# A change to a kernel

A Trainium2 kernel in raw Bass. Each change is traced through the code before it is run; then its result is given, and at the end why.

## The inputs

From the reference program:

~~~python
kernel_name = 'mk_xattn_ffn_d1_seqx_r2_d04c1f'
~~~

The reference program's inputs, by name, type and shape:

~~~text
x: float32 [8, 512, 512]
ctx_1024: float32 [8, 77, 512]
mask_BxSxS2_bk1: bool [8, 512, 77]
L0_xattn_W_merge: float32 [512, 512]
L0_xattn_b_merge: float32 [512]
L0_ffn_sim_matrix: float32 [512, 16]
L0_ffn_gates: float32 [16]
L0_ffn_q_proj: float32 [16, 512, 64]
L0_ffn_k_proj: float32 [16, 512, 64]
L0_ffn_v_proj: float32 [16, 512, 64]
L0_ffn_o_proj: float32 [16, 64, 512]
~~~

## The kernel

This version passes the check below. Parts that the changes do not touch are left out, as marked.

~~~python
from contextlib import ExitStack
import concourse.bass as bass
from concourse import mybir
ALU = mybir.AluOpType
ACT = mybir.ActivationFunctionType
AX = mybir.AxisListType
F32 = mybir.dt.float32
F32R = mybir.dt.float32r
U8 = mybir.dt.uint8
P = 128
NEG_INF = -1.0e9
CAUSAL_FILL = -1.0e30
LN_EPS = 1e-5
NORM_FLOOR = 1e-12
HEAD_SCALE = 0.125
LEAD = 16
QK_T_AT = {12: 0, 16: 1, 28: 2, 0: 3}
SCORES_AT = {16: 0, 18: 1, 29: 2, 2: 3}
GATES_AT = {17: 0, 19: 1, 30: 2, 3: 3}
PROBS_T_AT = {18: 0, 20: 1, 31: 2, 4: 3}
GATES_T_AT = {21: 0, 5: 1}
VALUES_AT = {22: 0, 6: 1}
MIX_AT = {23: (0, 0), 24: (0, 1), 25: (0, 2), 26: (0, 3),
          7: (1, 0), 8: (1, 1), 9: (1, 2), 10: (1, 3)}
PROJECT_AT = {27: [(0, 0)], 28: [(0, 1)], 30: [(1, 0), (1, 1)],
              11: [(2, 0)], 12: [(2, 1)], 14: [(3, 0), (3, 1)]}
Y_AT = {29: 0, 31: 1, 13: 2, 15: 3}
STATS_SLOT, NORM_SLOT, H_T_SLOT, LOGITS_SLOT = 0, 1, 3, 4
LOGITS_T_SLOT = 5
class Seq:
    def __init__(self):
        self.base, self.k, self.static = 0, 0, 0
    def step(self):
        self.k += 1
        return self.base + self.k
    def now(self):
        return self.base + self.k
    def bank(self):
        return (self.static + self.k - 1) % 2
    def enter(self, turn, per):
        assert per % 2 == 0
        self.first = self.base + self.k
        self.base, self.static, self.k = self.first + per * turn, self.first, 0
    def leave(self, per, turns):
        assert self.k == per, (self.k, per)
        self.base = self.static = self.first + per * turns
        self.k = 0
def products(a, b):
    return ((a[0], b[0]), (a[0], b[1]), (a[1], b[0]))
def cross_attention_then_experts_kernel(nc, x, ctx_in, mask, merge_t, bias, sim, gates, w_qkv, w_o, out):
    B, S, D = x.shape
    C = ctx_in.shape[1]
    E = sim.shape[1]
    DH = w_qkv.shape[2] // E // 3
    TILES = S // P
    KC = D // P
    Q3 = 3 * DH
    PAIRS = E // 2
    SLOTS = TILES * PAIRS
    OC = E * DH // P
    HALF = OC // 2
    CP = C + 1
    CE = CP + CP % 2
    assert TILES == 4 and KC == 4 and PAIRS == 8 and DH == 64 and SLOTS == 32 and B == 8
    W_COLS = w_qkv.shape[1] * w_qkv.shape[2]
    W_PIECE = W_COLS // B
    x2_dram = nc.dram_tensor("x2_scratch", (B, S, D), F32, kind="Internal").ap()
    whole = ExitStack()
    with whole:
        def alloc(stack):
            def sb(name, shape, dt=F32):
                return stack.enter_context(nc.sbuf_tensor(name, shape, dt))
            def ps(name):
                return stack.enter_context(nc.psum_tensor(name, [P, 512], F32))
            def sem(name):
                return stack.enter_context(nc.semaphore(name))
            def pair(name, shape):
                return (sb(name + "_hi", shape, F32R), sb(name + "_lo", shape, F32R))
            return sb, ps, sem, pair
# ... lines 80 to 92 left out
        first = ExitStack()
        with first:
            sb, ps, sem, pair = alloc(first)
            X = [sb(f"X{p}", [P, TILES, D]) for p in range(2)]
            XR = [sb(f"XR{p}", [P, TILES, D]) for p in range(2)]
            CTX = [sb(f"CTX{p}", [C, D]) for p in range(2)]
            ctx = [pair(f"ctx{p}", [CP, D]) for p in range(2)]
            MASK = [sb(f"MASK{p}", [P, TILES, C], U8) for p in range(2)]
# ... lines 101 to 105 left out
            fill = sb("fill", [P, TILES, C])
# ... lines 107 to 110 left out
            G = pair("G", [CP, D])
# ... lines 112 to 186 left out
            dve_own = sem("dve_own")
            def steps(eng, step, own=None, per=0):
                step(0, 0, True, True, False, False)
                step(1, 1, True, True, True, False)
# ... lines 191 to 201 left out
            def turns(i, p):
                return i // 2 + 1 if isinstance(i, int) else (i - p) // 2 + 1
            FREE = 2
            def from_batch(i, least):
                return not isinstance(i, int) or i >= least
            with nc.Block() as block:
                @block.sync
                def _(sp):
                    def tiles_of(dram, i):
                        return dram[bass.ds(i, 1)].rearrange("b (t p) d -> p (b t) d", p=P)
# ... lines 212 to 254 left out
                def _(pool):
# ... lines 256 to 259 left out
                    pool.affine_select(out=ident[:], in_=ones_f[:], compare_op=ALU.is_equal, fill=0.0, base=0,
                                       pattern=[[-1, P]], channel_multiplier=1).then_inc(pool_init, 1)
                    pool.memset(causal_f[:], 0.0).then_inc(pool_init, 1)
                    pool.wait_ge(pool_init, 5)
                    pool.affine_select(out=causal_f[:], in_=causal_f[:], compare_op=ALU.is_ge, fill=CAUSAL_FILL,
                                       base=0, pattern=[[-1, P]], channel_multiplier=1).then_inc(pool_init, 1)
                    pool.iota(rev[:], pattern=[[-1, E]], base=E, channel_multiplier=0,
                              allow_small_or_imprecise_dtypes=True).then_inc(pool_init, 1)
                    def power(m, p):
                        pool.wait_ge(var_ready, m + 1)
                        pool.tensor_tensor(row_scale[p][:], var_in[:], neg_half[:], ALU.pow).then_inc(scale_ready, 1)
                    def masks(i, p):
                        pool.tensor_scalar(keep[:], MASK[p][:], -1.0, 1.0, ALU.mult, ALU.add)
                        pool.tensor_scalar(fill[:], MASK[p][:], NEG_INF, None, ALU.mult).then_inc(mask_ready, 1)
                    def step(i, p, score, ahead, back, tail):
                        if score:
# ... lines 276 to 303 left out
                    def split_x(i, c):
                        act.wait_ge(xT_moved, KC * i + c + 1)
                        if from_batch(i, 1) or c >= 2:
                            act.wait_ge(xT_used, KC * i + c - 1)
                        act.activation(xT[c % 2][0][:], psXT[c % 2][:], ACT.Copy).then_inc(xT_hi, 1)
                    def split_ahead(m):
                        act.wait_ge(ctxT_moved, m + 1)
                        if from_batch(m, 1):
                            act.wait_ge(xT_used, KC * m)
                        act.activation(ctxT[0][:, :, 0:C], psCT_v[:, :, 0:C], ACT.Copy).then_inc(ctxT_hi, 1)
                        split_x(m, 0)
                        split_x(m, 1)
                    def centre(m, p):
                        act.wait_ge(ld_ctx[p], 16 * turns(m, p))
                        if from_batch(m, 1):
                            act.wait_ge(ctxT_moved, m)
                        act.activation(ctx_centred[:], CTX[p][:], ACT.Copy, scale=-1.0 / D, accum_out=ctx_mean[:, 0:1]
                                       ).then_inc(ctx_summed, 1)
                        act.wait_ge(ctx_summed, m + 1)
                        act.activation(ctx_centred[:], CTX[p][:], ACT.Identity, bias=ctx_mean[:, 0:1]
                                       ).then_inc(centred, 1)
# ... lines 325 to 391 left out
                def _(dve):
                    own = Seq()
                    def link(ins):
                        ins.then_inc(dve_own, 1)
                        dve.wait_ge(dve_own, own.step())
                    def lo(dst, src, hi, signal):
                        dve.tensor_tensor(dst, src, hi.bitcast(F32), ALU.subtract).then_inc(signal, 1)
                    def row_stats(m, p):
                        dve.wait_ge(ld_x[p], 16 * turns(m, p))
                        for t in range(TILES):
                            dve.bn_stats(stats[:, t, :], X[p][:, t, :])
                        dve.drain()
                        for t in range(TILES):
                            last = dve.bn_aggr(mv[:, t, :], stats[:, t, :])
                        link(last)
                        if from_batch(m, 1):
                            dve.wait_ge(scale_ready, m)
                        dve.tensor_scalar(var_in[:], mv[:, :, 1], LN_EPS, float(D), ALU.add, ALU.mult
                                          ).then_inc(var_ready, 1)
                    def split_x(i, c):
                        dve.wait_ge(xT_hi, KC * i + c + 1)
                        lo(xT[c % 2][1][:], psXT[c % 2][:], xT[c % 2][0][:], xT_lo)
                    def split_ahead(m):
                        dve.wait_ge(ctxT_hi, m + 1)
                        lo(ctxT[1][:, :, 0:C], psCT_v[:, :, 0:C], ctxT[0][:, :, 0:C], ctxT_lo)
                        split_x(m, 0)
                        split_x(m, 1)
                    def mask_scores(i, p):
# ... lines 420 to 429 left out
                        dve.wait_ge(scores_read, i + 1)
                        link(dve.tensor_tensor(scores[:], scores[:], fill[:], ALU.add))
                        dve.tensor_reduce(neg_max[:], scores[:], AX.X, ALU.max, negate=True).then_inc(max_ready, 1)
                    def add_residual(i, p, t):
                        dve.wait_ge(x2_summed, TILES * (i - 2) + t + 1)
                        dve.wait_ge(resid_kept, i - 1)
                        dve.tensor_tensor(XR[p][:, t, :], psX2[t % 2][:], XR[p][:, t, :], ALU.add
                                          ).then_inc(x2_added, 1)
                    def step(i, p, score, ahead, back, tail):
# ... lines 439 to 450 left out
                        if isinstance(i, int) and i == 0:
                            dve.wait_ge(ld_sim, 16)
                            dve.tensor_tensor(sim_sq[:], sim_f[:], sim_f[:], ALU.mult).then_inc(dve_init, 1)
                            dve.wait_ge(sim_summed, 1)
                            dve.tensor_scalar(sim_ss[:], psG[:, 0:E], NORM_FLOOR ** 2, None, ALU.max
                                              ).then_inc(sim_summed, 1)
                        if ahead:
# ... lines 458 to 465 left out
                        if isinstance(i, int) and i == B - 2:
                            link(dve.tensor_scalar(gate_e[:], gate_e[:], 1.0, None, ALU.add))
                            link(dve.reciprocal(gate_e[:], gate_e[:]))
                            dve.tensor_scalar(neg_sig[:], gate_e[:], -1.0, None, ALU.mult).then_inc(const_ready, 1)
                            dve.wait_ge(sim_normed, 1)
                            for c in range(KC):
# ... lines 472 to 488 left out
                def _(pe):
                    def move_ctx(m):
                        pe.wait_ge(centred, m + 1)
                        if from_batch(m, 1):
                            pe.wait_ge(ctxT_lo, m)
                        for c in range(KC):
                            last = pe.transpose(psCT_v[:, c, 0:C], ctx_centred[:, c * P:(c + 1) * P],
                                                ident[0:C, 0:C])
                        last.then_inc(ctxT_moved, 1)
                    def move_x(m, p, c):
                        if c == 0:
                            pe.wait_ge(ld_x[p], 16 * turns(m, p))
                        if from_batch(m, 1) or c >= 2:
                            pe.wait_ge(xT_lo, KC * m + c - 1)
                        for t in range(TILES):
                            last = pe.transpose(psXT[c % 2][:, t * P:(t + 1) * P], X[p][:, t, c * P:(c + 1) * P],
                                                ident[:])
                        last.then_inc(xT_moved, 1)
                    def sum_scores(i, c):
                        pe.wait_ge(xT_lo, KC * i + c + 1)
                        if c == 0:
                            pe.wait_ge(ctxT_lo, i + 1)
                            if from_batch(i, 1):
                                pe.wait_ge(scoresT_out, i)
                        for n, (a, b) in enumerate(products(ctxT, xT[c % 2])):
                            last = pe.matmul(psST[0:CE, :], a[:, c, :], b[:],
                                             start=(c == 0 and n == 0), stop=(c == KC - 1 and n == 2))
                        last.then_inc(xT_used, 1)
                    def sum_x2(i, p, t):
                        if t == 0:
                            pe.wait_ge(G_lo, i - 1)
                            pe.wait_ge(ctx_lo, i - 1)
                        pe.wait_ge(x2_added, FREE + TILES * (i - 2) + t - 1)
                        for k, (a, b) in enumerate(products(ctx[p], G)):
                            last = pe.matmul(psX2[t % 2][:], a[:, t * P:(t + 1) * P], b[:],
                                             start=(k == 0), stop=(k == 2))
                        last.then_inc(x2_summed, 1)
                    def step(i, p, score, ahead, back, tail):
# ... lines 527 to 550 left out
                        if back:
                            pe.wait_ge(att_lo, i)
                            if isinstance(i, int) and i == 1:
                                pe.wait_ge(merge_lo, 1)
                                pe.wait_ge(bias_placed, 32)
                                pe.wait_ge(sim_summed, 2)
                            else:
                                pe.wait_ge(G_lo, i - 1)
                            for t in range(TILES):
# ... lines 560 to 580 left out
        experts_block(nc, whole, alloc, x2_dram, w_o, out, Wqkv, simn, ident, ident_r, causal_r, rev, neg_sig,
                      neg_half, const_ready, X2, x2_in, st_x2, (B, S, D, E, DH, TILES, KC, Q3, PAIRS, SLOTS, OC, HALF))
def experts_block(nc, whole, alloc, x2_dram, w_o, out, Wqkv, simn, ident, ident_r, causal_r, rev, neg_sig,
                  neg_half, const_ready, X2, x2_in, st_x2, sizes):
    B, S, D, E, DH, TILES, KC, Q3, PAIRS, SLOTS, OC, HALF = sizes
    N_TILES = B * TILES
    PW = 2 * Q3
    GK = 32 + E
    sb, ps, sem, pair = alloc(whole)
    Wo = pair("Wo", [P, OC, D])
    H = sb("H", [P, D])
    hT = [pair(f"hT{p}", [P, D]) for p in range(2)]
    acc = [sb(f"acc{k}", [P, Q3]) for k in range(2)]
    nat = [sb(f"nat{p}", [P, Q3]) for p in range(2)]
    qkT = pair("qkT", [DH, 2, S])
    V = pair("V", [P, TILES, 2, DH])
    probs = [sb(f"probs{p}", [P, S]) for p in range(2)]
    probsT = [pair(f"probsT{h}", [P, (4 * h + 3) * P]) for h in range(2)]
    attT = [sb(f"attT{h}", [P, 2 * P]) for h in range(2)]
    gates_q = sb("gates_q", [P, (TILES + 1) * 64])
    gatesT = sb("gatesT", [GK, S], F32R)
    spread = sb("spread", [GK, OC, P], F32R)
    mixed_f = [sb(f"mixed_f{p}", [P, 2, 2 * P]) for p in range(2)]
    mixedT = pair("mixedT", [P, OC, 2 * P])
    resid = [sb(f"resid{p}", [P, D]) for p in range(2)]
    RW = sb("RW", [P, TILES, E])
# ... lines 607 to 630 left out
    wo_hi, wo_lo = sem("wo_hi"), sem("wo_lo")
# ... lines 632 to 638 left out
    moved_lo = sem("moved_lo")
    logits_moved, logitT_zero = sem("logits_moved"), sem("logitT_zero")
    qkv_summed = sem("qkv_summed")
    expert_added = sem("expert_added")
    nat_ready = sem("nat_ready")
    v_hi, v_lo = sem("v_hi"), sem("v_lo")
    scored = sem("scored")
    neg_max_ready = sem("neg_max_ready")
    exp_done = sem("b_exp_done")
    valued = sem("valued")
    inv_made = sem("inv_made")
    gates_divided = sem("gates_divided")
    attT_out = sem("attT_out")
    mix_hi, mix_lo = sem("mix_hi"), sem("mix_lo")
    spread_made = sem("spread_made")
    projected = sem("projected")
    y_ready = sem("y_ready")
    gate_in_ready, gate_exp_ready = sem("gate_in_ready"), sem("gate_exp_ready")
    rw_ready = sem("rw_ready")
    own2 = sem("own2")
    MOVES, HIS = 26, 18
    WO_EVERY = 2
    LOOP = B - 3
    def bodies(eng, body, seqs):
        body(0, True, False, True)
        body(1, True, True, True)
        with eng.Fori(0, LOOP) as n:
            for s, per in seqs:
                s.enter(n, per)
            body(n + 2, True, True, True)
            for s, per in seqs:
                s.leave(per, LOOP)
        body(B - 1, True, True, False)
        body(B, False, True, False)
    def job_lists(k, b, qkv, lead, last_prep):
        j, g = divmod(k, PAIRS)
        prepare = qkv and (last_prep or j < TILES - 1)
        own = k >= LEAD
        return j, g, prepare, (qkv if own else lead), (b if own else b - 1)
    def tile_copies(k, qkv, lead):
        if k in QK_T_AT and (lead if k == 0 else qkv):
            return QK_T_AT[k]
        return None
    def place(i):
        return slice((1 - i % 2) * P, (2 - i % 2) * P)
    def keys_of(half, i):
        blocks = 2 * (i - i % 2) + 3
        return half[:].rearrange("p (s l) -> p s l", l=P)[:, 1 - i % 2:blocks:2, :]
    def y_bank(i, qkv):
        return psO if qkv or i < TILES - 1 else psQ[0]
    def v_twice(i):
        return nat[i % 2][:, 2 * DH:Q3].unsqueeze(1).broadcast_to([P, 2, DH])
    with nc.Block() as block:
        @block.sync
        def _(sp):
            for p in range(2):
                sp.wait_ge(st_x2[p], 16 * B)
            def load_wo(n):
                if n >= 2:
                    sp.wait_ge(wo_lo, n - 1)
                sp.dma_start(mixed_f[n % 2][:].rearrange("p a l -> p (a l)"), w_o[:, n, :]).then_inc(ld_wo[n % 2], 16)
            def row(dram, b, t):
                return dram.rearrange("b (t p) d -> (b t) p d", p=P)[bass.ds(TILES * b + t, 1)].rearrange(
                    "a p d -> p (a d)")
            def store_y(b, i):
                sp.wait_ge(y_ready, TILES * b + i + 1)
                sp.dma_start(row(out, b, i), resid[i % 2][:]).then_inc(y_out[i % 2], 16)
            def load_resid(b, i):
                if not isinstance(b, int) or TILES * b + i >= 2:
                    sp.wait_ge(y_out[i % 2], 16 * (2 * b + i // 2))
                sp.dma_start(resid[i % 2][:], row(x2_dram, b, i)).then_inc(res_in[i % 2], 16)
            def body(b, qkv, lead, prep):
                for j in range(TILES):
                    if qkv and (prep or j < TILES - 1):
                        sp.wait_ge(h_ready, TILES * b + j + 1)
                        sp.dma_start(X2[:], row(x2_dram, b, j + 1)).then_inc(x2_in, 16)
                    if not lead and j < 2:
                        for n in range(OC // 2):
                            load_wo(j * OC // 2 + n)
                    if lead and j == 0:
                        load_resid(b - 1, 2)
                        load_resid(b - 1, 3)
                    if lead and j == 1:
                        store_y(b - 1, 2)
                        store_y(b - 1, 3)
                    if qkv and j == 2:
                        load_resid(b, 0)
                        load_resid(b, 1)
                    if qkv and j == 3:
                        store_y(b, 0)
                        store_y(b, 1)
            bodies(sp, body, [])
            for p in range(2):
                sp.wait_ge(y_out[p], 16 * (N_TILES // 2))
        @block.gpsimd
        def _(pool):
            def powers(t, p):
                pool.wait_ge(stats_ready, t + 1)
                pool.tensor_tensor(pow_tmp[:, 0:1], mv[:, 1:2], eps[:], ALU.add)
                pool.tensor_scalar(pow_tmp[:, 1:2], mv[:, 1:2], float(D), None, ALU.mult)
                pool.drain()
                pool.tensor_tensor(pow_out[p][:, 0:1], pow_tmp[:, 0:1], neg_half[:, 0:1], ALU.pow
                                   ).then_inc(pow_done, 1)
                pool.drain()
                for _ in range(2):
                    pool.tensor_tensor(pow_tmp[:, 1:2], pow_tmp[:, 1:2], pow_out[p][:, 0:1], ALU.mult)
                    pool.drain()
                pool.tensor_scalar(pow_tmp[:, 1:2], pow_tmp[:, 1:2], NORM_FLOOR ** 2, None, ALU.max)
                pool.drain()
                pool.tensor_tensor(pow_out[p][:, 1:2], pow_tmp[:, 1:2], neg_half[:, 0:1], ALU.pow
                                   ).then_inc(norm_done, 1)
            pool.memset(eps[:], LN_EPS).then_inc(eps_made, 1)
            pool.wait_ge(eps_made, 1)
            pool.memset(gates_q[:], 0.0).then_inc(spread_made, 1)
            pool.memset(logitT[:], 0.0).then_inc(logitT_zero, 1)
            powers(0, 0)
            done = 1
            for p in range(2):
                pool.memset(probs[p][:], 0.0).then_inc(spread_made, 1)
                done += 1
            pool.wait_ge(spread_made, done)
            for sign, base in (None, None), (1, 0), (-1, DH - 1):
                for p in range(2):
                    for row in (0, 32):
                        rows = probs[p][row:row + E, :].rearrange("k (c m) -> k c m", m=P)
                        if sign is None:
                            pool.memset(rows, 1.0).then_inc(spread_made, 1)
                        else:
                            shift = sign * 2 * DH * p * OC // 2
                            pool.affine_select(out=rows, in_=rows, compare_op=ALU.is_ge, fill=0.0, base=base + shift,
                                               pattern=[[sign * 2 * DH, OC // 2], [sign, P]],
                                               channel_multiplier=-sign * DH).then_inc(spread_made, 1)
                        done += 1
                pool.wait_ge(spread_made, done)
            for p in range(2):
                pool.tensor_copy(spread[:, p * OC // 2:(p + 1) * OC // 2, :],
                                 probs[p][0:GK, :].rearrange("k (c m) -> k c m", m=P)).then_inc(spread_made, 1)
            def body(b, qkv, lead, prep):
                for k in range(SLOTS):
                    j, g, prepare, attn, ab = job_lists(k, b, qkv, lead, prep)
                    t = TILES * b + j
                    if prepare and g == STATS_SLOT:
                        powers(t + 1, (j + 1) % 2)
                    if not lead and k % WO_EVERY == 0 and k < WO_EVERY * OC:
                        n = k // WO_EVERY
                        pool.wait_ge(wo_hi, n + 1)
                        pool.tensor_tensor(Wo[1][:, n, :], mixed_f[n % 2][:].rearrange("p a l -> p (a l)"),
                                           Wo[0][:, n, :].bitcast(F32), ALU.subtract).then_inc(wo_lo, 1)
                    if attn and k in GATES_AT:
                        i = GATES_AT[k]
                        a = TILES * ab + i
                        pool.wait_ge(inv_made, a + 1)
                        pool.wait_ge(rw_ready, a + 1)
                        twice = gates_q[:, i * 64:(i + 1) * 64].rearrange("p (r e) -> p r e", r=2)[:, :, 0:E]
                        rw = RW[:, i, :].unsqueeze(1).broadcast_to([P, 2, E])
                        inv = p_inv[i % 2][:].unsqueeze(2).broadcast_to([P, 2, E])
                        pool.tensor_tensor(twice, rw, inv, ALU.mult).then_inc(gates_divided, 1)
                    if attn and k in MIX_AT:
                        h, u = MIX_AT[k]
                        pool.wait_ge(mix_hi, 2 * TILES * ab + 4 * h + u + 1)
                        pair_of = slice(2 * u, 2 * u + 2)
                        pool.tensor_tensor(mixedT[1][:, pair_of, :], mixed_f[u % 2][:],
                                           mixedT[0][:, pair_of, :].bitcast(F32), ALU.subtract).then_inc(mix_lo, 1)
            bodies(pool, body, [])
        @block.scalar
        def _(act):
            moves = Seq()
            def copy_h(t, p):
                if not isinstance(t, int) or t >= 2:
                    act.wait_ge(qkv_summed, PAIRS * (t - 1))
                act.wait_ge(moved, moves.step())
                act.activation(hT[p][0][:], psT[moves.bank()][:], ACT.Copy).then_inc(moved_hi, 1)
            def gate(t):
                act.wait_ge(gate_in_ready, t + 1)
                act.activation(gate_exp[:], gate_in[:], ACT.Exp).then_inc(gate_exp_ready, 1)
            def copy_logits():
                act.wait_ge(moved, moves.step())
                act.activation(logitT[0:2 * E, :], psT[moves.bank()][0:2 * E, 0:P], ACT.Copy).then_inc(moved_hi, 1)
            copy_h(0, 0)
            act.wait_ge(logitT_zero, 1)
            copy_logits()
            gate(0)
            def body(b, qkv, lead, prep):
                for k in range(SLOTS):
                    j, g, prepare, attn, ab = job_lists(k, b, qkv, lead, prep)
                    t = TILES * b + j
                    if prepare and g == H_T_SLOT:
                        copy_h(t + 1, (j + 1) % 2)
                    if not lead and k % WO_EVERY == 0 and k < WO_EVERY * OC:
                        n = k // WO_EVERY
                        act.wait_ge(ld_wo[n % 2], 16 * (n // 2 + 1))
                        act.activation(Wo[0][:, n, :], mixed_f[n % 2][:].rearrange("p a l -> p (a l)"), ACT.Copy
                                       ).then_inc(wo_hi, 1)
                    if attn and k in PROBS_T_AT:
                        i = PROBS_T_AT[k]
                        n = moves.step()
                        act.wait_ge(moved, n)
                        if not isinstance(ab, int) or ab >= 1:
                            act.wait_ge(valued, 2 * (ab - 1) + i // 2 + 1)
                        act.activation(keys_of(probsT[i // 2][0], i),
                                       psT[moves.bank()][:, 0:(i + 1) * P].rearrange("p (s l) -> p s l", l=P),
                                       ACT.Copy).then_inc(moved_hi, 1)
                    i = tile_copies(k, qkv, lead)
                    if i is not None:
                        bt = b - 1 if k == 0 else b
                        n = moves.step()
                        act.wait_ge(moved, n)
                        if not isinstance(b, int) or bt >= 1:
                            act.wait_ge(scored, TILES * bt)
                            act.wait_ge(valued, 2 * bt)
                        src = psT[moves.bank()][0:DH, 0:2 * P].rearrange("p (a s) -> p a s", a=2)
                        act.activation(qkT[0][:, :, i * P:(i + 1) * P], src, ACT.Copy).then_inc(moved_hi, 1)
                        act.activation(V[0][:, i, :, :], v_twice(i), ACT.Copy).then_inc(v_hi, 1)
                    if attn and k in GATES_T_AT:
                        h = GATES_T_AT[k]
                        n = moves.step()
                        act.wait_ge(moved, n)
                        act.activation(gatesT[:, h * 2 * P:(h + 1) * 2 * P], psT[moves.bank()][0:GK, 0:2 * P], ACT.Copy
                                       ).then_inc(moved_hi, 1)
                    if attn and k in MIX_AT:
                        h, u = MIX_AT[k]
                        act.wait_ge(moved_lo, moves.step())
                        if h == 1:
                            act.wait_ge(projected, 8 * ab + 3 + u // 2)
                        elif not isinstance(ab, int) or ab >= 1:
                            act.wait_ge(projected, 8 * (ab - 1) + 7 + u // 2)
                        act.activation(mixedT[0][:, 2 * u:2 * u + 2, :], mixed_f[u % 2][:], ACT.Copy
                                       ).then_inc(mix_hi, 1)
                    if prepare and g == LOGITS_SLOT:
                        copy_logits()
                    if attn and k in SCORES_AT:
                        i = SCORES_AT[k]
                        act.wait_ge(neg_max_ready, TILES * ab + i + 1)
                        if isinstance(ab, int) and ab == 0 and i < 2:
                            act.wait_ge(spread_made, 17)
                        act.activation(probs[i % 2][:, 0:(i + 1) * P], psM[:, 0:(i + 1) * P], ACT.Exp,
                                       bias=neg_mx[i % 2][:, 1:2], scale=HEAD_SCALE,
                                       accum_out=p_sum[i % 2][:]).then_inc(exp_done, 1)
                    if attn and k in VALUES_AT:
                        h = VALUES_AT[k]
                        act.wait_ge(valued, 2 * ab + h + 1)
                        act.activation(attT[h][:], psM[:, 0:2 * P], ACT.Copy).then_inc(attT_out, 1)
                    if prepare and g == LOGITS_SLOT + 2:
                        gate(t + 1)
            bodies(act, body, [(moves, MOVES)])
        @block.vector
        def _(dve):
            own, moves, his = Seq(), Seq(), Seq()
            def link(ins):
                ins.then_inc(own2, 1)
                dve.wait_ge(own2, own.step())
            def lo(dst, cols, dst_hi, view=None):
                moves.step()
                bank = psT[moves.bank()]
                src = bank[:, cols] if view is None else view(bank)
                dve.wait_ge(moved_hi, his.step())
                dve.tensor_tensor(dst, src, dst_hi.bitcast(F32), ALU.subtract).then_inc(moved_lo, 1)
            def row_stats(t):
                dve.wait_ge(x2_in, 16 * (t + 1))
                dve.bn_stats(stats[:], X2[:])
                dve.drain()
                dve.bn_aggr(mv[:], stats[:]).then_inc(stats_ready, 1)
            def normalise(t, p):
                dve.wait_ge(pow_done, t + 1)
                dve.tensor_scalar(H[:], X2[:], mv[:, 0:1], pow_out[p][:, 0:1], ALU.subtract, ALU.mult
                                  ).then_inc(h_ready, 1)
            def read_logits(t, p):
                dve.wait_ge(logits_moved, t + 1)
                dve.wait_ge(norm_done, t + 1)
                n = moves.step()
                his.step()
                bank = psT[moves.bank()]
                link(dve.scalar_tensor_tensor(out=logit_lo[:], in0=bank[:, P + E:P + 2 * E],
                                              scalar=pow_out[p][:, 1:2], in1=neg_sig[:], op0=ALU.mult, op1=ALU.add))
                dve.scalar_tensor_tensor(out=logit[:], in0=bank[:, P:P + E], scalar=pow_out[p][:, 1:2],
                                         in1=logit_lo[:], op0=ALU.mult, op1=ALU.add).then_inc(moved_lo, 1)
                dve.wait_ge(moved_lo, n)
            def gates_1():
                link(dve.tensor_reduce(g1[:, 0:1], logit[:], AX.X, ALU.max))
                link(dve.scalar_tensor_tensor(out=rank[:], in0=logit[:], scalar=g1[:, 0:1], in1=rev[:],
                                              op0=ALU.is_equal, op1=ALU.mult))
                link(dve.tensor_reduce(g1[:, 1:2], rank[:], AX.X, ALU.max))
                link(dve.tensor_scalar(pick1[:], rev[:], g1[:, 1:2], None, ALU.is_equal))
                link(dve.scalar_tensor_tensor(out=other[:], in0=pick1[:], scalar=CAUSAL_FILL, in1=logit[:],
                                              op0=ALU.mult, op1=ALU.add))
                link(dve.tensor_reduce(g1[:, 2:3], other[:], AX.X, ALU.max))
            def gates_2(t, p):
                link(dve.scalar_tensor_tensor(out=rank[:], in0=other[:], scalar=g1[:, 2:3], in1=rev[:],
                                              op0=ALU.is_equal, op1=ALU.mult))
                link(dve.tensor_reduce(g1[:, 3:4], rank[:], AX.X, ALU.max))
                dve.tensor_scalar(active[:], logit[:], 0.0, None, ALU.is_gt)
                dve.tensor_scalar(g1[:, 4:5], g1[:, 0:1], 0.0, None, ALU.is_le)
                dve.tensor_scalar(g1[:, 5:6], g1[:, 0:1], -1.0, 0.0, ALU.mult, ALU.min)
                link(dve.scalar_tensor_tensor(out=picks[:], in0=rev[:], scalar=g1[:, 3:4], in1=pick1[:],
                                              op0=ALU.is_equal, op1=ALU.add))
                dve.tensor_scalar(gate_in[:], logit[:], 0.0, g1[:, 5:6], ALU.max, ALU.add).then_inc(gate_in_ready, 1)
                link(dve.scalar_tensor_tensor(out=chosen[:], in0=picks[:], scalar=g1[:, 4:5], in1=active[:],
                                              op0=ALU.mult, op1=ALU.add))
            def gates_3(t, j):
                dve.wait_ge(gate_exp_ready, t + 1)
                link(dve.tensor_tensor(chosen[:], chosen[:], gate_exp[:], ALU.mult))
                link(dve.tensor_reduce(g1[:, 6:7], chosen[:], AX.X, ALU.add))
                link(dve.reciprocal(g1[:, 7:8], g1[:, 6:7]))
                if not isinstance(t, int) or t >= TILES:
                    dve.wait_ge(gates_divided, t - TILES + 1)
                dve.tensor_scalar(RW[:, j, :], chosen[:], g1[:, 7:8], None, ALU.mult).then_inc(rw_ready, 1)
            row_stats(0)
            normalise(0, 0)
# ... lines 947 to 950 left out
            gates_3(0, 0)
            def body(b, qkv, lead, prep):
                for k in range(SLOTS):
                    j, g, prepare, attn, ab = job_lists(k, b, qkv, lead, prep)
                    t = TILES * b + j
                    tp = j % 2
                    if qkv:
# ... lines 958 to 960 left out
                        for e in range(2):
                            src = psQ[g % 4][:, e * Q3:(e + 1) * Q3]
                            w = RW[:, j, 2 * g + e:2 * g + e + 1]
                            if g == 0:
                                dve.tensor_scalar(acc[e][:], src, w, None, ALU.mult).then_inc(expert_added, 1)
                            else:
                                dve.wait_ge(expert_added, 2 * (SLOTS * b + k) + e - 1)
                                dve.scalar_tensor_tensor(out=acc[e][:], in0=src, scalar=w, in1=acc[e][:],
                                                         op0=ALU.mult, op1=ALU.add).then_inc(expert_added, 1)
                    if qkv and g == PAIRS - 1:
                        dve.wait_ge(expert_added, 2 * (SLOTS * b + k + 1))
                        dve.tensor_tensor(nat[tp][:], acc[0][:], acc[1][:], ALU.add).then_inc(nat_ready, 1)
                    if attn and k in Y_AT:
                        i = Y_AT[k]
                        a = TILES * ab + i
                        dve.wait_ge(projected, 2 * a + 2)
                        dve.wait_ge(res_in[i % 2], 16 * (2 * ab + i // 2 + 1))
                        dve.tensor_tensor(resid[i % 2][:], y_bank(i, qkv)[:], resid[i % 2][:], ALU.add).then_inc(y_ready, 1)
                    if attn and k in SCORES_AT:
                        i = SCORES_AT[k]
                        dve.wait_ge(scored, TILES * ab + i + 1)
                        link(dve.tensor_reduce(neg_mx[i % 2][:, 0:1], psM[:, 0:(i + 1) * P], AX.X, ALU.max,
                                               negate=True))
                        dve.tensor_scalar(neg_mx[i % 2][:, 1:2], neg_mx[i % 2][:, 0:1], HEAD_SCALE, None, ALU.mult
                                          ).then_inc(neg_max_ready, 1)
                    if prepare and g == LOGITS_T_SLOT:
# ... lines 987 to 989 left out
                    if attn and k in PROBS_T_AT:
                        i = PROBS_T_AT[k]
                        lo(keys_of(probsT[i // 2][1], i), None, keys_of(probsT[i // 2][0], i),
                           lambda bank: bank[:, 0:(i + 1) * P].rearrange("p (s l) -> p s l", l=P))
                    n = tile_copies(k, qkv, lead)
                    if n is not None:
                        bt = b - 1 if k == 0 else b
                        lo(qkT[1][:, :, n * P:(n + 1) * P], None, qkT[0][:, :, n * P:(n + 1) * P],
                           lambda bank: bank[0:DH, 0:2 * P].rearrange("p (a s) -> p a s", a=2))
                        dve.wait_ge(v_hi, TILES * bt + n + 1)
                        dve.tensor_tensor(V[1][:, n, :, :], v_twice(n), V[0][:, n, :, :].bitcast(F32),
                                          ALU.subtract).then_inc(v_lo, 1)
                    if attn and k in GATES_T_AT:
                        h = GATES_T_AT[k]
                        where = (slice(32, GK), slice(h * 2 * P, (h + 1) * 2 * P))
                        lo(gatesT[where], None, gatesT[where], lambda bank: bank[32:GK, 0:2 * P])
                    if attn and k in MIX_AT:
                        h, u = MIX_AT[k]
                        m = 8 * ab + 4 * h + u + 1
                        dve.wait_ge(moved, moves.step())
                        dve.wait_ge(attT_out, 2 * ab + h + 1)
                        if not isinstance(b, int) or m > 2:
                            dve.wait_ge(mix_lo, m - 2)
                        else:
                            dve.wait_ge(wo_lo, OC)
                        dve.tensor_tensor(mixed_f[u % 2][:],
                                          psT[moves.bank()][:].rearrange("p (c l) -> p c l", c=2),
# ... lines 1017 to 1020 left out
                    if attn and k in GATES_AT:
                        i = GATES_AT[k]
                        a = TILES * ab + i
                        dve.wait_ge(exp_done, a + 1)
                        if not isinstance(b, int) or a >= 2:
                            dve.wait_ge(gates_divided, a - 1)
                        dve.reciprocal(p_inv[i % 2][:], p_sum[i % 2][:]).then_inc(inv_made, 1)
# ... lines 1028 to 1037 left out
        def _(pe):
            moves, his = Seq(), Seq()
            def next_bank(ready, value, has_high=True):
                n = moves.step()
                if has_high:
                    his.step()
                if not isinstance(n, int) or n >= 3:
                    pe.wait_ge(moved_lo, n - 2)
                pe.wait_ge(ready, value)
                return psT[moves.bank()]
            def move_h(t):
                bank = next_bank(h_ready, t + 1)
                for c in range(KC):
                    last = pe.transpose(bank[:, c * P:(c + 1) * P], H[:, c * P:(c + 1) * P], ident[:])
                last.then_inc(moved, 1)
            def sum_logits(p, h_moved):
                bank = next_bank(moved_lo, h_moved)
                order = [(0, c) for c in range(KC - 1)] + [(1, c) for c in range(KC)] + [(0, KC - 1)]
                for n, (part, c) in enumerate(order):
                    rows = (2 - part) * E
                    last = pe.matmul(bank[0:rows, 0:P], simn[:, c, 0:2 - part, :].rearrange("p r e -> p (r e)"),
                                     hT[p][part][:, c * P:(c + 1) * P], start=(n == 0), stop=(n == len(order) - 1),
                                     skip_group_check=True)
                last.then_inc(moved, 1)
                return bank, his.now()
            def move_logits(bank, job):
                pe.wait_ge(moved_hi, job)
                pe.transpose(bank[:, P:2 * P], logitT[:], ident[:]).then_inc(logits_moved, 1)
# ... lines 1066 to 1068 left out
            def body(b, qkv, lead, prep):
                qk_moved = {}
                h_moved = logits = None
                probs_moved, gates_in_place = {}, {}
                for k in range(SLOTS):
                    j, g, prepare, attn, ab = job_lists(k, b, qkv, lead, prep)
                    t = TILES * b + j
                    tp = j % 2
                    if qkv:
                        n = SLOTS * b + k
                        if not isinstance(b, int) or n >= 4:
                            pe.wait_ge(expert_added, 2 * (n - 3))
                        for c in range(KC):
# ... lines 1082 to 1085 left out
                        last.then_inc(qkv_summed, 1)
                    if k == 0 and not lead:
                        move_logits(*first_logits)
                    if prepare and g == H_T_SLOT:
# ... lines 1090 to 1093 left out
                    if attn and k in PROBS_T_AT:
                        i = PROBS_T_AT[k]
                        bank = next_bank(exp_done, TILES * ab + i + 1)
                        for s in range(i + 1):
                            last = pe.transpose(bank[:, s * P:(s + 1) * P], probs[i % 2][:, s * P:(s + 1) * P],
                                                ident[:])
                        last.then_inc(moved, 1)
                        probs_moved[i] = moves.now()
                    i = tile_copies(k, qkv, lead)
                    if i is not None:
                        bank = next_bank(nat_ready, TILES * (b - 1 if k == 0 else b) + i + 1)
                        for s in range(2):
                            last = pe.transpose(bank[:, s * P:(s + 1) * P], nat[i % 2][:, s * DH:s * DH + P],
                                                ident[:])
                        last.then_inc(moved, 1)
                        qk_moved[i] = moves.now()
                    if attn and k in GATES_T_AT:
                        h = GATES_T_AT[k]
                        bank = next_bank(gates_divided, TILES * ab + 2 * h + 2)
                        for s in range(2):
                            last = pe.transpose(bank[:, place(s)], gates_q[:, (2 * h + s) * 64:(2 * h + s + 2) * 64],
                                                ident[:])
                        last.then_inc(moved, 1)
                        gates_in_place[h] = moves.now()
                    if attn and k in MIX_AT:
                        h, u = MIX_AT[k]
                        if isinstance(ab, int) and ab == 0 and (h, u) == (0, 0):
                            pe.wait_ge(spread_made, 17)
                        bank = next_bank(moved_lo, gates_in_place[h], has_high=False)
                        for s in range(2):
                            last = pe.matmul(bank[:, s * 2 * P:(s + 1) * 2 * P], spread[:, 2 * u + s, :],
                                             gatesT[:, h * 2 * P:(h + 1) * 2 * P], start=True, stop=True)
                        last.then_inc(moved, 1)
                    if attn and k in SCORES_AT:
                        i = SCORES_AT[k]
                        if i % 2 == 1:
                            pe.wait_ge(exp_done, TILES * ab + i)
                        elif i == 2:
                            pe.wait_ge(attT_out, 2 * ab + 1)
                        elif not isinstance(ab, int) or ab >= 1:
                            pe.wait_ge(attT_out, 2 * ab)
                        pe.wait_ge(moved_lo, qk_moved[i])
                        cols = slice(0, (i + 1) * P)
                        for n, (q, kk) in enumerate(products(qkT, qkT)):
                            last = pe.matmul(psM[:, cols], q[:, 0, i * P:(i + 1) * P], kk[:, 1, cols],
                                             start=(n == 0), stop=(n == 2), skip_group_check=True)
                            if n == 0:
                                pe.matmul(psM[:, i * P:(i + 1) * P], ident_r[:], causal_r[:], start=False,
                                          stop=False, skip_group_check=True)
                        last.then_inc(scored, 1)
                    if attn and k in VALUES_AT:
# ... lines 1145 to 1151 left out
                        for m, (s, n) in enumerate(order):
                            cols = slice(0, P if s == last_keys else 2 * P)
                            v, x = products(V, probsT[h])[n]
                            last = pe.matmul(psM[:, cols], v[:, s, :, :].rearrange("p r d -> p (r d)"),
# ... lines 1156 to 1158 left out
                    if prepare and g == LOGITS_SLOT:
                        logits = sum_logits(1 - tp, h_moved)
                    for i, part in PROJECT_AT.get(k, []) if attn else []:
                        a = TILES * ab + i
                        pe.wait_ge(mix_lo, 8 * ab + 4 * (i // 2) + 2 * part + 2)
                        bank = y_bank(i, qkv)
                        if part == 0 and bank is psO and not (isinstance(ab, int) and a == 0):
                            pe.wait_ge(y_ready, a)
                        pe.wait_ge(wo_lo, OC)
                        for c in range(part * HALF, (part + 1) * HALF):
                            for n, (x, w) in enumerate(products(mixedT, Wo)):
                                last = pe.matmul(bank[:], x[:, c, place(i)], w[:, c, :],
                                                 start=(c == 0 and n == 0), stop=(c == OC - 1 and n == 2))
                        last.then_inc(projected, 1)
            bodies(pe, body, [(moves, MOVES), (his, HIS)])
OWN_STEPS = 4 * (7 + 4 + 3) + 4
_OUTS = [((8, 512, 512), 'float32')]
def kernel(x, ctx_1024, mask_BxSxS2_bk1, L0_xattn_W_merge, L0_xattn_b_merge, L0_ffn_sim_matrix, L0_ffn_gates,
# ... lines 1177 to 1181 left out
    E, D, DH = L0_ffn_q_proj.shape
    def rows_on_partitions(w):
        return w.reshape(-1, 128, w.shape[-1]).transpose(1, 0, 2)
    merge = _np.asarray(L0_xattn_W_merge)
    qkv = _np.stack([_np.asarray(w) for w in (L0_ffn_q_proj, L0_ffn_k_proj, L0_ffn_v_proj)], 2)
    laid = {
# ... lines 1188 to 1193 left out
        "gates": _np.asarray(L0_ffn_gates),
        "w_qkv": rows_on_partitions(qkv.transpose(1, 0, 2, 3).reshape(D, E * 3 * DH)),
        "w_o": rows_on_partitions(_np.asarray(L0_ffn_o_proj).reshape(E * DH, D)),
    }
    nc = _bacc.Bacc("TRN2", target_bir_lowering=False, num_devices=1)
    arrays, args = {}, []
    for name, a in laid.items():
        a = _np.ascontiguousarray(a)
        arrays[f"in_{name}"] = a
        args.append(nc.dram_tensor(f"in_{name}", a.shape, _mybir.dt.from_np(a.dtype), kind="ExternalInput").ap())
    for i, (shape, dtype) in enumerate(_OUTS):
        dt = _mybir.dt.from_np(_np.dtype(dtype))
        args.append(nc.dram_tensor(f"out_{i}", shape, dt, kind="ExternalOutput").ap())
# ... lines 1207 to 1210 left out
~~~

## The check

Each version is built for the chip and then run in the instruction-level simulator with its race detector on. The run must end, and the outputs must be finite and agree with the reference within bounds. A version can fail by a data race, a semaphore race, a deadlock, NaN or inf, wrong values, a read of memory that it has not written, or a refusal by the build. The simulator fills memory that was never written with NaN and refuses most reads of bytes that still belong to an earlier tile. The race detector takes semaphore waits and drains, with what follows from them, as order. Queue order serves between TensorE's matmuls and transposes, except in the row-tile case below; on another engine it does not order a compute instruction's write after an earlier compute instruction's read, whatever the distance. It also counts as data races, when nothing orders them, two engines on one PSUM bank and 32-partition quadrant, reads included; two matmuls from different row tiles of one tiling mode into one bank and quadrant; and two Pool instructions in which different Q7 cores both read or both write the same 16 partitions, the cores being counted from each operand's start partition. A wait on an engine's compute instruction covers its earlier compute instructions. Most reads of SBUF or PSUM bytes last written under another tensor's name are refused, padding included.

## Change 1, to the kernel above

~~~diff
--- before.py
+++ after.py
@@ -657,7 +657,7 @@
     rw_ready = sem("rw_ready")
     own2 = sem("own2")
     MOVES, HIS = 26, 18
-    WO_EVERY = 2
+    WO_AT = [4 + 2 * n for n in range(OC)]
     LOOP = B - 3
     def bodies(eng, body, seqs):
         body(0, True, False, True)
@@ -707,14 +707,16 @@
                 if not isinstance(b, int) or TILES * b + i >= 2:
                     sp.wait_ge(y_out[i % 2], 16 * (2 * b + i // 2))
                 sp.dma_start(resid[i % 2][:], row(x2_dram, b, i)).then_inc(res_in[i % 2], 16)
+            load_wo(0)
+            load_wo(1)
             def body(b, qkv, lead, prep):
                 for j in range(TILES):
                     if qkv and (prep or j < TILES - 1):
                         sp.wait_ge(h_ready, TILES * b + j + 1)
                         sp.dma_start(X2[:], row(x2_dram, b, j + 1)).then_inc(x2_in, 16)
-                    if not lead and j < 2:
-                        for n in range(OC // 2):
-                            load_wo(j * OC // 2 + n)
+                    if not lead and j < 3:
+                        for n in range(2):
+                            load_wo(2 * (j + 1) + n)
                     if lead and j == 0:
                         load_resid(b - 1, 2)
                         load_resid(b - 1, 3)
@@ -752,35 +754,34 @@
             pool.memset(gates_q[:], 0.0).then_inc(spread_made, 1)
             pool.memset(logitT[:], 0.0).then_inc(logitT_zero, 1)
             powers(0, 0)
-            done = 1
-            for p in range(2):
-                pool.memset(probs[p][:], 0.0).then_inc(spread_made, 1)
-                done += 1
-            pool.wait_ge(spread_made, done)
-            for sign, base in (None, None), (1, 0), (-1, DH - 1):
-                for p in range(2):
-                    for row in (0, 32):
-                        rows = probs[p][row:row + E, :].rearrange("k (c m) -> k c m", m=P)
-                        if sign is None:
-                            pool.memset(rows, 1.0).then_inc(spread_made, 1)
-                        else:
-                            shift = sign * 2 * DH * p * OC // 2
-                            pool.affine_select(out=rows, in_=rows, compare_op=ALU.is_ge, fill=0.0, base=base + shift,
-                                               pattern=[[sign * 2 * DH, OC // 2], [sign, P]],
-                                               channel_multiplier=-sign * DH).then_inc(spread_made, 1)
-                        done += 1
-                pool.wait_ge(spread_made, done)
-            for p in range(2):
-                pool.tensor_copy(spread[:, p * OC // 2:(p + 1) * OC // 2, :],
-                                 probs[p][0:GK, :].rearrange("k (c m) -> k c m", m=P)).then_inc(spread_made, 1)
+            def spread_step(step):
+                p, n = divmod(step, 4)
+                pool.wait_ge(spread_made, 1 + 7 * p + 2 * n)
+                if n == 3:
+                    pool.tensor_tensor(spread[:, p * OC // 2:(p + 1) * OC // 2, :],
+                                       probs[0][0:GK, :].rearrange("k (c m) -> k c m", m=P),
+                                       probs[1][0:GK, :].rearrange("k (c m) -> k c m", m=P), ALU.add
+                                       ).then_inc(spread_made, 1)
+                for copy in range(2) if n < 3 else []:
+                    rows = probs[copy][:].rearrange("k (c m) -> k c m", m=P)
+                    if n == 0:
+                        pool.memset(rows, 1.0).then_inc(spread_made, 1)
+                    else:
+                        sign, first = ((1, 0), (-1, DH - 1))[n - 1]
+                        shift = sign * (2 * DH * p * OC // 2 + 32 * DH * copy)
+                        pool.affine_select(out=rows, in_=rows, compare_op=ALU.is_ge, fill=0.0, base=first + shift,
+                                           pattern=[[sign * 2 * DH, OC // 2], [sign, P]],
+                                           channel_multiplier=-sign * DH).then_inc(spread_made, 1)
             def body(b, qkv, lead, prep):
                 for k in range(SLOTS):
                     j, g, prepare, attn, ab = job_lists(k, b, qkv, lead, prep)
                     t = TILES * b + j
                     if prepare and g == STATS_SLOT:
                         powers(t + 1, (j + 1) % 2)
-                    if not lead and k % WO_EVERY == 0 and k < WO_EVERY * OC:
-                        n = k // WO_EVERY
+                    if not lead and 1 <= k <= 8:
+                        spread_step(k - 1)
+                    if not lead and k in WO_AT:
+                        n = WO_AT.index(k)
                         pool.wait_ge(wo_hi, n + 1)
                         pool.tensor_tensor(Wo[1][:, n, :], mixed_f[n % 2][:].rearrange("p a l -> p (a l)"),
                                            Wo[0][:, n, :].bitcast(F32), ALU.subtract).then_inc(wo_lo, 1)
@@ -824,8 +825,8 @@
                     t = TILES * b + j
                     if prepare and g == H_T_SLOT:
                         copy_h(t + 1, (j + 1) % 2)
-                    if not lead and k % WO_EVERY == 0 and k < WO_EVERY * OC:
-                        n = k // WO_EVERY
+                    if not lead and k in WO_AT:
+                        n = WO_AT.index(k)
                         act.wait_ge(ld_wo[n % 2], 16 * (n // 2 + 1))
                         act.activation(Wo[0][:, n, :], mixed_f[n % 2][:].rearrange("p a l -> p (a l)"), ACT.Copy
                                        ).then_inc(wo_hi, 1)
@@ -870,7 +871,7 @@
                         i = SCORES_AT[k]
                         act.wait_ge(neg_max_ready, TILES * ab + i + 1)
                         if isinstance(ab, int) and ab == 0 and i < 2:
-                            act.wait_ge(spread_made, 17)
+                            act.wait_ge(spread_made, 15)
                         act.activation(probs[i % 2][:, 0:(i + 1) * P], psM[:, 0:(i + 1) * P], ACT.Exp,
                                        bias=neg_mx[i % 2][:, 1:2], scale=HEAD_SCALE,
                                        accum_out=p_sum[i % 2][:]).then_inc(exp_done, 1)
@@ -1118,7 +1119,7 @@
                     if attn and k in MIX_AT:
                         h, u = MIX_AT[k]
                         if isinstance(ab, int) and ab == 0 and (h, u) == (0, 0):
-                            pe.wait_ge(spread_made, 17)
+                            pe.wait_ge(spread_made, 15)
                         bank = next_bank(moved_lo, gates_in_place[h], has_high=False)
                         for s in range(2):
                             last = pe.matmul(bank[:, s * 2 * P:(s + 1) * 2 * P], spread[:, 2 * u + s, :],
~~~

### Trace

1. The diff, in order.
 - `WO_AT = [4 + 2 * n for n in range(OC)]` replaces `WO_EVERY = 2`. With E = 16 and DH = 64, OC = 8, so the slots are 4, 6, ..., 18.
 - sync: `load_wo(0)` and `load_wo(1)` move before `body`. Two loads follow at each of j = 0, 1, 2. Touched: `mixed_f[0..1]`, `ld_wo`, `wo_lo`.
 - gpsimd: the start-up build of `spread` in `probs` goes and `spread_step` enters. Touched: `probs[0..1]`, `spread`, `spread_made`.
 - gpsimd body: steps at k = 1..8 and the `Wo[1]` pieces at `WO_AT`.
 - scalar body: the `Wo[0]` pieces at `WO_AT`, and the wait on `spread_made` goes from 17 to 15.
 - tensor: the wait on `spread_made` goes from 17 to 15.

2. Coverage of the w_o pieces. Before the body come n = 0, 1. `load_wo(2 * (j + 1) + n)` gives 2,3 at j=0, 4,5 at j=1 and 6,7 at j=2. All eight appear once, in order. Only `body(0, True, False, True)` has `lead` false, so the loads, the steps and the `Wo` work each happen in one body.

3. Could a load overwrite a piece still being read? `load_wo(n)` waits `wo_lo >= n - 1`, met by Pool's subtract of piece n-2. That subtract waited `wo_hi >= n - 1`, so ScalarE's copy of the same buffer is finished too. ScalarE waits `ld_wo[n % 2] >= 16 * (n // 2 + 1)`: 16, 16, 32, 32, ..., 64, 64. Each parity has one DMA in flight, because load n+2 is issued only after piece n was consumed. The Trainium skill's DMA page warns about two DMAs sharing one semaphore; that does not arise here.

4. The hoisted loads no longer follow `h_ready >= 1`. Could they hit memory of the first phase? They still follow `sp.wait_ge(st_x2[p], 16 * B)` for both p, so the stores out of the first phase have landed. The compute of that phase belongs to the earlier `nc.Block()`, whose end comes before this block. `mixed_f` has no other writer until VectorE at k = 23. The hoist therefore depends on nothing that was supplied only by `h_ready`.

5. Does the sync queue now stall an X2 load that others need?
 - j=0: X2 tile 1 is issued, load 2 waits `wo_lo` 1 (Pool k=4), load 3 waits 2 (k=6).
 - j=1: `h_ready` 2 comes from the normalise in tile 0's slots, then X2 tile 2 is issued. Its reader is row_stats in tile 1's slots. Pool reaches k=6 before `powers(2, 0)` at k=8, so there is no cycle.
 - Load 4 waits 3 (k=8), and load 5 waits 4 (k=10).
 - j=2: `h_ready` 3 needs `pow_done` 3 from Pool k=8. X2 tile 3 is issued before load 6 (`wo_lo` 5, k=12) and load 7 (`wo_lo` 6, k=14).
 - ScalarE needs load 6 at k=16 and load 7 at k=18, both enabled by then. Pool k=16 needs `stats_ready` 4, from X2 tile 3, already issued.
 - j=3: X2 tile 4 follows two resid loads with no wait, since TILES*0+i < 2. Every wait points to an earlier slot.

6. ScalarE and Pool at the later pieces. Pool k=17 waits `inv_made` 1, which needs `exp_done` 1 from ScalarE k=16. ScalarE k=16 first copies piece 6, which needs only `wo_lo` 5. ScalarE k=18 copies piece 7 and needs `wo_lo` 6 from Pool k=14. Pool k=18 then needs `wo_hi` 8. No pair waits on the other in a loop.

7. Count of `spread_made`. The `gates_q` memset gives 1. Step 0 waits 1 and leaves 3. Step 1 waits 3, leaves 5; step 2 waits 5, leaves 7; step 3 waits 7, leaves 8. Steps 4 to 7 wait `1 + 7 + 2 * n` = 8, 10, 12, 14 and leave 10, 12, 14, 15. The final count is 15, as ScalarE and TensorE wait. Each Pool wait names the total of all increments issued so far, so no other increment can satisfy it early.

8. Is each in-place step ordered? The GPSIMD page says consecutive Pool instructions are no barrier between cores. Here every operand starts at partition 0 and every step waits for the completion of all of the previous one. The step 4 memset overwrites `probs`, read by step 3's add; its wait for 8 includes that add. The two selects within a step touch different buffers.

9. Do the selects give the right pattern? The view of `probs[copy]` is [128, 4, 128]. The first condition is 512p + 2048·copy + 128c + m - 64k >= 0. The second is 63 minus the shift, minus 128c, minus m, plus 64k >= 0. With pos = 512p + 128c + m, this keeps 64k' <= pos <= 64k' + 63, where k' = k - 32·copy.
 - Copy 0, p=0: pos 0..511, rows 0..7 hold ones. p=1: pos 512..1023, rows 8..15.
 - Copy 0 from row 16: 64k' >= 1024, all zero.
 - Copy 1 under row 32: the upper bound is at most -1, all zero. Rows 32..47 repeat rows 0..15.
 
 The old code worked on 16-row slices counted from their own start and gave the same rows. Rows 16..31 were zero and are zero in both copies. The supports are disjoint, so the sum is 0 or 1.

10. Is anything in `spread` or `probs` unwritten? The memsets fill all 128 rows and 512 columns. The adds write rows 0..47 of columns 0..3 and 4..7 of `spread`, all that TensorE reads. Later `probs` transposes read `0:(i+1)*P`, just what Exp wrote. The add takes two F32 SBUF inputs and writes F32R, as Pool's `Wo[1]` subtract does; 0 and 1 survive rounding.

11. ScalarE's first writes to `probs` are at k=16 and k=18 behind `spread_made >= 15`, so Pool's last read at k=8 is complete. Its later writes follow on the same waits. TensorE's first read of `spread` at k=23 waits 15 as well.

12. Which orderings left with the removed waits? Pool's `powers(0, 0)` ends by reading `pow_tmp[:, 1:2]` with no drain after it, and `powers(1, 1)` writes that column. The old `spread_made` waits lay between them. Is there a race now? `powers(1, 1)` waits `stats_ready` 2, incremented by VectorE in the body. The call of `read_logits(0, 0)` is left out, but `gates_3(0, 0)` before the body uses its result, and `read_logits` holds `dve.wait_ge(norm_done, t + 1)`. That is the completion of the very read, so the chain `norm_done` 1, then `stats_ready` 2, orders the write. At k=8 the same chain serves with `norm_done` 2.

13. The other memsets: `gates_q` is rewritten at k=17, after step 0's wait for 1. `logitT` keeps `logitT_zero`. VectorE's first writes of `mixed_f` at k=23 and 24 wait `wo_lo` 8 (m = 1, 2), after the last Pool read at k=18. TensorE's projection at k=27 waits `wo_lo` 8 too.

14. Weighing: no fault was met. The riskiest new access is the reuse of `pow_tmp[:, 1:2]` after the start-up waits went, closed by `dve.wait_ge(norm_done, t + 1)` ahead of `stats_ready`. Next is the reuse of `probs` between halves, closed by the wait for 8. The forecast is that the version passes; the remaining doubt lies in the unprinted start-up lines.

Verdict before the run: it passes the check (chance of passing: 90 in 100).

### Result

The version passed the check.

## Why change 1 passed

A near version failed with a data race:

~~~text
RaceCondition: Serialization hazard (Pool instruction with Q7 core 0 reading SBUF partitions 32-47 then Pool instruction with Q7 core 2 reading SBUF partitions 32-47): the earlier instruction is Pool instruction #84 and engine Pool is only synchronized with Pool instructions through #82 when the current instruction issues; two Q7 cores both reading, or both writing, the same 16 SBUF partitions at the same time can corrupt data and hang the Pool engine (seen on trn2 hardware). Make the Pool engine wait for the earlier instruction's completion before it issues the current one.
Earlier instruction:
[cut]
~~~

From that version to this one (the hunks that bear on the fault; 3 others are left out):

~~~diff
--- before.py
+++ after.py
@@ -756,26 +756,21 @@
             powers(0, 0)
             def spread_step(step):
-                p, n = divmod(step, 6)
-                base = 1 + 8 * p
-                if n == 0:
-                    pool.memset(probs[p][:], 0.0).then_inc(spread_made, 1)
-                elif n == 1:
-                    pool.wait_ge(spread_made, base + 1)
-                    for row in (0, 32):
-                        rows = probs[p][row:row + E, :].rearrange("k (c m) -> k c m", m=P)
+                p, n = divmod(step, 4)
+                pool.wait_ge(spread_made, 1 + 7 * p + 2 * n)
+                if n == 3:
+                    pool.tensor_tensor(spread[:, p * OC // 2:(p + 1) * OC // 2, :],
+                                       probs[0][0:GK, :].rearrange("k (c m) -> k c m", m=P),
+                                       probs[1][0:GK, :].rearrange("k (c m) -> k c m", m=P), ALU.add
+                                       ).then_inc(spread_made, 1)
+                for copy in range(2) if n < 3 else []:
+                    rows = probs[copy][:].rearrange("k (c m) -> k c m", m=P)
+                    if n == 0:
                         pool.memset(rows, 1.0).then_inc(spread_made, 1)
-                elif n in (2, 4):
-                    sign, first = ((1, 0), (-1, DH - 1))[n // 4]
-                    pool.wait_ge(spread_made, base + 1 + n)
-                    for row in (0, 32):
-                        rows = probs[p][row:row + E, :].rearrange("k (c m) -> k c m", m=P)
-                        shift = sign * 2 * DH * p * OC // 2
+                    else:
+                        sign, first = ((1, 0), (-1, DH - 1))[n - 1]
+                        shift = sign * (2 * DH * p * OC // 2 + 32 * DH * copy)
                         pool.affine_select(out=rows, in_=rows, compare_op=ALU.is_ge, fill=0.0, base=first + shift,
                                            pattern=[[sign * 2 * DH, OC // 2], [sign, P]],
                                            channel_multiplier=-sign * DH).then_inc(spread_made, 1)
-                elif n == 5:
-                    pool.wait_ge(spread_made, base + 7)
-                    pool.tensor_copy(spread[:, p * OC // 2:(p + 1) * OC // 2, :],
-                                     probs[p][0:GK, :].rearrange("k (c m) -> k c m", m=P)).then_inc(spread_made, 1)
             def body(b, qkv, lead, prep):
                 for k in range(SLOTS):
~~~

The place most likely to break is a `spread_step` select followed by Pool work that does not wait for it. The rule, from the check and the message, counts Q7 cores from each operand's start partition. Two Pool instructions may not have different cores read the same 16 partitions unless a wait for the earlier one's completion or an explicit drain separates them.

The near version selected on `probs[p][row:row + E, :]` with row 32, so core 0 read partitions 32-47. A start-0 operand that spans those partitions has core 2 read them. Its own `tensor_copy` waited for `base + 7`, the full count after 1 + 2 + 2 + 2 increments. The unguarded neighbour is likely at k = 4. The call that places its steps is not shown; if it too ran step k - 1 at slot k, step 3 did nothing there, and the row-32 select of k = 3 was followed by the `Wo[1][:, n, :]` subtract reading `mixed_f` from partition 0. That subtract waits only on `wo_hi`, which does not carry the completion of that select. The message is cut and does not name the pair.

This version takes `rows = probs[copy][:]`, start 0 on all 128 partitions, and puts the row-32 copy into `shift` instead. Each core then keeps its own partitions across selects, subtracts and `powers`. In the kernel before the change, row-32 operands were also used, but `pool.wait_ge(spread_made, done)` followed each group before `body`. A chip run of either version: not run.

The trace in hindsight. The forecast was right. Step 8 comes closest to deciding it: it says every operand starts at partition 0, the fact that removes the core conflict. It uses that only for order within `spread_step`, and never pairs a select with the `Wo[1]` subtract of k = 4 or with `powers`; the last step ranks `pow_tmp` as the main risk. The count to 15, the waits 8, 10, 12, 14 and the select bounds all recount. Steps 5 and 12 rest partly on left-out VectorE lines for the `row_stats` and `read_logits` calls; the pass settles both doubts for the simulator.

To carry over. When Pool set-up work is moved from a fenced prologue into a body with other Pool instructions, compare the start partition of each moved operand with those of its unfenced Pool neighbours, since the checker counts Q7 cores from that start.
